# A change to a kernel

A Trainium2 kernel in raw Bass for eight cores. Each change is traced through the code before it is run; then its result is given, and at the end why.

## The inputs

From the reference program:

~~~python
kernel_name = 'mk_seq_postln_d1_jaxref_2048_8fdde7'
def setup_inputs(seed: int = 0):
    np.random.seed(seed)
    _w = jnp.asarray
    def _L0_attn_setup():
        import jax, jax.numpy as jnp
        import numpy as np
        import math
        H = 16
        DN = 128
        DR = 64
        DV = 128
        ROPE_BASE = 10000.0
        def _rope_cos_sin(seq_len, dim, dtype):
            inv_freq = 1.0 / ROPE_BASE ** (jnp.arange(0, dim, 2, dtype=jnp.float32) / dim)
            t = jnp.arange(seq_len, dtype=jnp.float32)
            freqs = t[:, None] * inv_freq[None, :]
            return (jnp.cos(freqs).astype(dtype), jnp.sin(freqs).astype(dtype))
        def _apply_rope(x, cos, sin):
            half = x.shape[-1] // 2
            x1, x2 = (x[..., :half], x[..., half:])
            c = cos[None, :, None, :]
            s = sin[None, :, None, :]
            return jnp.concatenate([x1 * c - x2 * s, x1 * s + x2 * c], axis=-1)
        key = jax.random.key(seed)
        ks = jax.random.split(key, 5)
        hidden = 2048
        B, S = (1, 2048)
        q_size = H * (DN + DR)
        v_size = H * DV
        std = 0.02
        return {'hidden_states': jax.random.normal(ks[0], (B, S, hidden), jnp.float32), 'Wq': jax.random.normal(ks[1], (q_size, hidden), jnp.float32) * std, 'Wk': jax.random.normal(ks[2], (q_size, hidden), jnp.float32) * std, 'Wv': jax.random.normal(ks[3], (v_size, hidden), jnp.float32) * std, 'Wo': jax.random.normal(ks[4], (hidden, v_size), jnp.float32) * std}
    _L0_attn_in = _L0_attn_setup()
    def _L0_ffn_setup():
        import jax, jax.numpy as jnp
        import numpy as np
        EPS = 1e-08
        def _quantize(w):
            gamma = jnp.mean(jnp.abs(w))
            return jnp.clip(jnp.round(w / (gamma + EPS)), -1.0, 1.0)
        def _bitlinear(x, w):
            return jnp.matmul(x, _quantize(w).T)
        key = jax.random.key(seed)
        k1, k2, k3, k4 = jax.random.split(key, 4)
        d, h = (2048, 5632)
        x = jax.random.normal(k1, (4, 2048, d), dtype=jnp.float32)
        w1 = jax.random.normal(k2, (h, d), dtype=jnp.float32)
        w2 = jax.random.normal(k3, (h, d), dtype=jnp.float32)
        w3 = jax.random.normal(k4, (d, h), dtype=jnp.float32)
        return {'x': x, 'w1': w1, 'w2': w2, 'w3': w3}
    _L0_ffn_in = _L0_ffn_setup()
    _d = {
        "L0_attn_hidden_states": _L0_attn_in["hidden_states"],
        "L0_attn_Wq": _L0_attn_in["Wq"],
        "L0_attn_Wk": _L0_attn_in["Wk"],
        "L0_attn_Wv": _L0_attn_in["Wv"],
        "L0_attn_Wo": _L0_attn_in["Wo"],
        "L0_ffn_w1": _L0_ffn_in["w1"],
        "L0_ffn_w2": _L0_ffn_in["w2"],
        "L0_ffn_w3": _L0_ffn_in["w3"],
    }
    _x0 = _d["L0_attn_hidden_states"]
    _d["L0_attn_hidden_states"] = jax.random.normal(jax.random.fold_in(jax.random.key(seed), 1), (2, 8192, 2048), dtype=_x0.dtype)
    del _x0
    return _d
~~~

## The kernel

This version passes the check below. Parts that the changes do not touch are left out, as marked.

~~~python
import math
from contextlib import ExitStack
import numpy as np
import concourse.bass as bass
import concourse.mybir as mybir
from concourse.bass_utils import run_bass_kernel_spmd
F32 = mybir.dt.float32
BF16 = mybir.dt.bfloat16
AF = mybir.ActivationFunctionType
ALU = mybir.AluOpType
AX = mybir.AxisListType
NCORE = 8
B, S, D = 2, 8192, 2048
H, DN, DR = 16, 128, 64
QK = H * (DN + DR)
FH = 5632
TOK = 2048
SC_NOPE = 1.0 / math.sqrt(128.0)
EPS_LN = 1e-5
GAMMA_EPS = 1e-8
W_NELEM = float(FH * D)
BASE = 16512
OUT_TOK = True
def rope_perm():
    perm = list(range(2048))
    for g in range(4):
        for i in range(4):
            perm += [2048 + (4 * g + i) * 64 + r for r in range(32)]
    for g in range(4):
        for i in range(4):
            perm += [2048 + (4 * g + i) * 64 + 32 + r for r in range(32)]
    return np.asarray(perm)
def rope_tables():
    inv_freq = (np.float32(1.0) / (np.float32(10000.0) ** (
        np.arange(0, DR, 2, dtype=np.float32) / np.float32(DR)))).astype(np.float32)
    t = np.arange(S, dtype=np.float32)
    freqs = t[:, None] * inv_freq[None, :]
    cos = np.cos(freqs).astype(np.float32)
    sin = np.sin(freqs).astype(np.float32)
    c2 = np.ascontiguousarray(np.tile(cos.T, (4, 1)))
    s2 = np.ascontiguousarray(np.tile(sin.T, (4, 1)))
    return c2, s2
class Mem:
    def __init__(self, nc):
        self.nc = nc
        self.top = BASE
        self.small()
        self.stage0 = self.top
        self.proj()
        self.top = self.stage0
        self.attn()
        self.top = self.stage0
        self.oproj()
        self.ffn()
    def put(self, name, cols, dtype, rows=128):
        size = cols * (4 if dtype == F32 else 2)
        off = (self.top + 31) // 32 * 32
        assert off + size <= 229344, (name, off, size)
        self.top = off + size
        return self.nc.alloc_sbuf_tensor_at(name, [rows, cols], dtype, offset=off)[:, :]
    def at(self, name, off, cols, dtype, rows=128):
        return self.nc.alloc_sbuf_tensor_at(name, [rows, cols], dtype, offset=off)[:, :]
    def small(self):
        self.ones_bf = self.put("ones_bf", 32, BF16)
        self.ones_f = self.put("ones_f", 1, F32)
        self.ones_row = self.put("ones_row", 128, F32, rows=1)
        self.nrow = self.put("nrow", 96, F32, rows=1)
        self.negmh = self.put("negmh", 16, F32)
        self.grow = self.put("grow", 4, F32, rows=1)
        self.gacc = self.put("gacc", 4, F32)
        self.thr = self.put("thr", 3, F32)
        self.negthr = self.put("negthr", 3, F32)
        self.eps = self.put("eps", 1, F32)
# ... lines 74 to 78 left out
    def proj(self):
        self.x = [self.put(f"x{i}", 8192, BF16) for i in range(4)]
        w0 = (self.top + 31) // 32 * 32
        self.w = self.put("w", 49152, BF16)
        self.wv = self.at("wv", w0, 32768, BF16)
# ... lines 84 to 88 left out
        self.rt2 = self.put("rt2", 512, F32)
        self.gt = [self.put(f"gt{i}", 2048, F32) for i in range(2)]
        self.gpart = self.put("gpart", NG, F32)
        self.nmx = self.put("nmx", NNORM, F32)
        self.nvals = self.put("nvals", 4 * NNORM, F32, rows=1)
        self.qred = self.put("qred", 20, F32, rows=1)
        self.kred = self.put("kred", 20, F32, rows=1)
    def attn(self):
        kn, kr, vh, qn, qr = [], [], [], [], []
        for i in range(2):
            kn.append(self.put(f"kn{i}", 8192, BF16))
            kr.append(self.put(f"kr{i}", 4096, BF16))
            vh.append(self.put(f"vh{i}", 8192, BF16))
            qn.append(self.put(f"qn{i}", 2048, BF16))
            qr.append(self.put(f"qr{i}", 2048, BF16))
            if i == 0:
                self.top += 16384
        self.kn, self.kr, self.vh, self.qn, self.qr = kn, kr, vh, qn, qr
        self.pt = [self.put(f"pt{i}", 1024, BF16) for i in range(4)]
        self.lacc = [self.put(f"lacc{i}", 1024, F32) for i in range(2)]
        self.lodd = self.put("lodd", 1024, F32)
        self.lrow = [self.put(f"lrow{i}", 512, F32, rows=1) for i in range(2)]
        self.lcol = [self.put(f"lcol{i}", 4, F32) for i in range(2)]
        self.rcol = [self.put(f"rcol{i}", 4, F32) for i in range(2)]
        self.rl = [self.put(f"rl{i}", 512, F32) for i in range(2)]
        self.attn_off = 229344 - 65536 - 64
        assert self.top <= self.attn_off, self.top
        self.attn_o = self.at("attn_o", self.attn_off, 32768, BF16)
    def oproj(self):
        self.wo = self.put("wo", 32768, BF16)
        self.y = [self.put(f"y{i}", 2048, F32) for i in range(2)]
        self.x1s = [self.put(f"x1s{i}", 2048, BF16) for i in range(2)]
        assert self.top <= self.stage0 + 32 + 90112
    def ffn(self):
        self.x1t = self.at("x1t", self.attn_off, 32768, BF16)
        self.yb = [self.at(f"yb{i}", self.attn_off + 8192 * i, 2048, F32) for i in range(8)]
        self.top = self.stage0
        self.h = self.put("h_sb", 45056, BF16)
        self.top = (self.top + 63) // 32 * 32
        w0 = self.top
        self.wf = [self.put(f"wf{i}", 2048, F32) for i in range(3)]
        w1 = self.top
        self.sgA = self.put("sgA", 2048, BF16)
        self.sgB = self.put("sgB", 2048, BF16)
        self.wq = [self.put(f"wq{i}", 2048, BF16) for i in range(4)]
        w2 = self.top
        self.sig = [self.put(f"sig{i}", 512, F32) for i in range(2)]
        self.xr = [self.at(f"xr{i}", w1 + 22528 + 1024 * i, 512, BF16) for i in range(2)]
        assert self.top <= self.attn_off, self.top
        self.w3 = [self.at("w3_0", w0, 11264, BF16), self.at("w3_1", w1, 11264, BF16)]
        assert w0 + 22528 <= w1 and w1 + 24576 <= w2
        self.yst = [self.at(f"yst{i}", w2 + 2048 * i, 512, F32) for i in range(2)]
SEMS = (
    ["init"]
    + [f"x_in{i}" for i in range(4)] + [f"w_in{i}" for i in range(24)] + ["tab_in0", "tab_in1"]
    + ["pe_chain", "act_evac", "dve_evac", "dve_rope", "sq_rope", "norm_mm", "norm_max", "norm_row", "norm_red"]
    + [f"k_out{i}" for i in range(6)] + [f"v_out{i}" for i in range(8)]
    + ["gt_in0", "gt_in1", "gamma_red", "gamma_acc", "gamma_pe", "gamma_act", "gamma_dve", "mh_dve", "mh_act"]
    + ["mh_pe", "mh_bc", "kq_in0", "kq_in1", "v_in0", "v_in1", "s_ready", "s_read", "l_acc", "av_mm",
       "l_col", "l_inv", "l_row", "l_bc", "o_evac"]
    + ["eye_in", "wo_in", "xo_in0", "xo_in1", "o_mm", "y3", "y3_bn", "y3_mv", "y3_ln", "y3_rs", "x1_norm", "x1_out0", "x1_out1", "xt_mm",
       "xt_ev"]
    + ["wf_in0", "wf_in1", "wf_in2", "sgn_act", "quant", "w3_sign", "w3_quant", "w3_out", "up_mm", "sig_act", "h_out", "w3_in0", "w3_in1", "xr_in0",
       "xr_in1", "dn_mm", "y4", "y4_out0", "y4_out1"] + [f"yb_in{i}" for i in range(8)]
    + ["y5", "y5_bn", "y5_mv", "y5_ln", "y5_rs", "y5_norm"] + [f"fin{i}" for i in range(8)]
)
GAMMA = [(i, name, r) for i, name in enumerate(("w1t", "w2t", "w3t")) for r in range(44)]
NG = len(GAMMA)
UNITS = [(1, quad, c) for quad in range(5) for c in range(4)] \
    + [(0, quad, c) for quad in range(5) for c in range(4)] \
    + [(0, quad, c) for c in range(4, 12) for quad in range(5)] \
    + [(0, quad, c) for quad in range(5) for c in range(12, 16)]
NNORM = len(UNITS)
VCHUNKS = list(range(12, 16)) + list(range(12))
GAMMA_UNIT0 = 10
def unit_tiles(quad):
    return (16, 20, 17, 21, 18, 22, 19, 23) if quad == 4 else tuple(range(4 * quad, 4 * quad + 4))
class ProjCount:
    def __init__(self):
        self.first, self.unit, self.evac = [], [], []
        self.act_after, self.pairs_after = [], []
        self.x_end, self.w_end = {}, {}
        act = pairs = 0
        for u, (q, quad, c) in enumerate(UNITS):
            self.first.append(len(self.unit))
            for j, tl in enumerate(unit_tiles(quad)):
                self.unit.append(u)
                if quad == 4:
                    pairs += j % 2
                    self.evac.append(("dve_evac", pairs if j % 2 else pairs + 1))
                else:
                    act += 1
                    self.evac.append(("act_evac", act))
                self.x_end[c] = self.w_end[(0 if q else 24) + tl] = len(self.unit)
            self.act_after.append(act)
            self.pairs_after.append(pairs)
        self.n_qk, self.act_qk = len(self.unit), act
        for i, c in enumerate(VCHUNKS):
            for _ in range(16):
                act += 1
                self.evac.append(("act_evac", act))
            self.x_end[c if c >= 12 else 16 + c] = self.n_qk + 16 * (i + 1)
        self.n = len(self.evac)
        self.act = act
P = ProjCount()
ROPE_UNITS = [u for u, (_, quad, _) in enumerate(UNITS) if quad == 4]
GAMMA_OF = {u: i for i, u in enumerate([u for u, (_, quad, _) in enumerate(UNITS) if quad < 4 and u >= GAMMA_UNIT0])}
GAMMA_V0 = len(GAMMA_OF)
def pe_proj(pe, m, s, pp):
    def norm(u):
        _, quad, _ = UNITS[u]
        b = 3072 + 512 * (u % 2)
        if quad == 4:
            pe.wait_ge(s["sq_rope"], P.pairs_after[u])
        else:
            pe.wait_ge(s["act_evac"], P.act_after[u])
        if u >= 2:
            pe.wait_ge(s["norm_max"], u - 1)
        for j in range(4):
            ps = pp[32 * j:32 * j + 32, b:b + 512]
            if quad == 4:
                ch = P.first[u] + 2 * j
                pe.matmul(ps, m.ones_bf, m.sqs[ch % 8], start=True, stop=False)
                mm = pe.matmul(ps, m.ones_bf, m.sqs[(ch + 1) % 8], start=False, stop=True)
            else:
                mm = pe.matmul(ps, m.ones_bf, m.sqs[(P.first[u] + j) % 8], start=True, stop=True)
        mm.then_inc(s["norm_mm"], 1)
    for u, (q, quad, c) in enumerate(UNITS):
        x = m.x[c % 4]
        if quad == 0 and (q or c >= 4):
            pe.wait_ge(s[f"x_in{c % 4}"], 16 * (c // 4 + 1))
        for j, tl in enumerate(unit_tiles(quad)):
            ch = P.first[u] + j
            if c == 0:
                pe.wait_ge(s[f"w_in{tl}"], 16 if q else 32)
            if ch >= 6:
                name, value = P.evac[ch - 6]
                pe.wait_ge(s[name], value)
            b = 512 * (ch % 6)
            for f in range(16):
                mm = pe.matmul(pp[:, b:b + 512], m.w[:, tl * 2048 + f * 128:tl * 2048 + f * 128 + 128],
                               x[:, f * 512:(f + 1) * 512], start=(f == 0), stop=(f == 15))
            mm.then_inc(s["pe_chain"], 1)
            if j == 1 and u:
                norm(u - 1)
    for i, c in enumerate(VCHUNKS):
        x = m.x[c % 4]
        if c < 12:
            pe.wait_ge(s[f"x_in{c % 4}"], 16 * (c // 4 + 5))
        for dvc in range(4):
            if i == 0:
                pe.wait_ge(s[f"w_in{4 * dvc}"], 48)
            for tb in range(4):
                ch = P.n_qk + 16 * i + 4 * dvc + tb
                name, value = P.evac[ch - 6]
                pe.wait_ge(s[name], value)
                b = 512 * (ch % 6)
                for f in range(16):
                    mm = pe.matmul(pp[:, b:b + 512], x[:, f * 512 + tb * 128:f * 512 + tb * 128 + 128],
                                   m.wv[:, dvc * 8192 + f * 512:dvc * 8192 + f * 512 + 512],
                                   start=(f == 0), stop=(f == 15))
                mm.then_inc(s["pe_chain"], 1)
            if i == 0 and dvc == 0:
                norm(NNORM - 1)
            if i == 15 and dvc == 2:
                pe.wait_ge(s["gamma_acc"], 3)
                pe.wait_ge(s["norm_max"], NNORM)
                pe.matmul(pp[0:1, 3072:3076], m.ones_f, m.gacc, start=True, stop=True).then_inc(s["gamma_pe"], 1)
    pe.wait_ge(s["gamma_dve"], 1)
    pe.matmul(pp[:, 3584:3587], m.ones_row, m.grow[0:1, 0:3], start=True, stop=True).then_inc(s["gamma_pe"], 1)
NQB = 64
SUM_AT = 6
KQ_DMAS = 10
def tile_slot(QB, t):
    return QB * 32 + t + (QB - (1 if t < SUM_AT else 0) if QB else 0)
def sum_slot(QB):
    return tile_slot(QB + 1, SUM_AT) - 1 if QB + 1 < NQB else tile_slot(QB, 31) + 1
def sum_count(QB, t):
    return QB * 33 + t + 1
def pe_attn(pe, m, s, pp):
    pe.wait_ge(s["mh_dve"], 3)
    pe.wait_ge(s["gamma_act"], 2)
    pe.matmul(pp[:, 3072:3088], m.ones_row, m.nrow[0:1, 72:88], start=True, stop=True).then_inc(s["mh_pe"], 1)
    def av(QB, t):
        h = QB // 4
        pe.wait_ge(s["s_read"], tile_slot(QB, t) + 1)
        if t == 0:
            pe.wait_ge(s[f"v_in{h % 2}"], 16 * (h // 2 + 1))
            if QB == 0:
                pe.wait_ge(s["mh_bc"], 1)
            if QB >= 2:
                pe.wait_ge(s["o_evac"], QB - 1)
        g = QB * 32 + t
        b = 3072 + 512 * (QB % 2)
        vh, pt = m.vh[h % 2], m.pt[g % 4]
        pe.matmul(pp[:, b:b + 512], vh[:, t * 128:(t + 1) * 128], pt[:, 0:512], start=(t == 0), stop=False)
        pe.matmul(pp[:, b:b + 512], vh[:, (t + 32) * 128:(t + 33) * 128], pt[:, 512:1024],
                  start=False, stop=(t == 31)).then_inc(s["av_mm"], 1)
    def row_sum(QB):
        sl = sum_slot(QB)
        b = 1024 * (sl % 3)
        pe.wait_ge(s["s_read"], sl - 2)
        pe.wait_ge(s["l_acc"], sum_count(QB, 32))
        la = m.lacc[QB % 2]
        pe.matmul(pp[0:1, b:b + 512], m.ones_f, la[:, 0:512], start=True, stop=False)
        pe.matmul(pp[0:1, b:b + 512], m.ones_f, la[:, 512:1024], start=False, stop=True).then_inc(s["s_ready"], 1)
    for QB in range(NQB):
        h, q0 = QB // 4, (QB % 4) * 512
        kn, kr, qn = m.kn[h % 2], m.kr[h % 2], m.qn[h % 2]
        qr = m.qr[h % 2]
        if QB % 4 == 0:
            pe.wait_ge(s[f"kq_in{h % 2}"], KQ_DMAS * 16 * (h // 2 + 1))
        for t in range(0, 32, 2):
            if QB and t == SUM_AT:
# ... lines 303 to 313 left out
            for x in range(2):
                sl = tile_slot(QB, t + x)
                b = 1024 * (sl % 3)
                for half in range(2):
                    k0 = (t + x + 32 * half) * 128
                    mm = pe.matmul(pp[:, b + 512 * half:b + 512 * half + 512], kn[:, k0:k0 + 128], qn[:, q0:q0 + 512],
                                   start=False, stop=True)
                mm.then_inc(s["s_ready"], 1)
            if t >= 2:
                av(QB, t - 2)
# ... lines 324 to 330 left out
def pe_oproj(pe, m, s, pp):
    for tb in range(16):
        pe.wait_ge(s["o_evac"], 61 + tb // 4)
        for j in range(4):
            c = tb * 4 + j
            if tb == 0:
                pe.wait_ge(s["s_read"], sum_slot(NQB - 1) + 1)
                pe.wait_ge(s["wo_in"], 64)
            else:
                pe.wait_ge(s["y3"], c - 3)
            for h in range(16):
                mm = pe.matmul(pp[:, 512 * j:512 * j + 512], m.attn_o[:, h * 2048 + tb * 128:h * 2048 + tb * 128 + 128],
                               m.wo[:, h * 2048 + j * 512:h * 2048 + j * 512 + 512], start=(h == 0), stop=(h == 15))
            mm.then_inc(s["o_mm"], 1)
            if j == 2 and tb:
                pe_turn(pe, m, s, pp, tb - 1)
def pe_turn(pe, m, s, pp, tb):
# ... lines 348 to 351 left out
    for j in range(4):
        if tb:
            pe.wait_ge(s["xt_ev"], 4 * tb + j - 3)
        for i in range(4):
            k = 4 * j + i
            mm = pe.matmul(pp[:, 2048 + 512 * j + 128 * i:2048 + 512 * j + 128 * i + 128],
                           m.x1s[tb % 2][:, k * 128:(k + 1) * 128], m.eye, start=True, stop=True)
        mm.then_inc(s["xt_mm"], 1)
def pe_ffn(pe, m, s, pp):
    for fh in range(2):
        for o in range(22):
            go = fh * 22 + o
            pe.wait_ge(s["quant"], 2 * (go + 1))
            for tc in range(4):
                u = 4 * go + tc
                b = 1024 * (u % 4)
                if u >= 4:
                    pe.wait_ge(s["h_out"], u - 3)
                else:
                    pe.wait_ge(s["xt_ev"], (16, 32, 62, 64)[tc])
                    pe.wait_ge(s["y3"], 64)
                if fh == 1 and o == 0:
                    pe.wait_ge(s["y4"], 64)
                for x in range(2):
                    wq = m.wq[(2 * go + x) % 4]
                    for f in range(16):
                        mm = pe.matmul(pp[:, b + 512 * x:b + 512 * x + 512], wq[:, f * 128:(f + 1) * 128],
                                       m.x1t[:, f * 2048 + tc * 512:f * 2048 + tc * 512 + 512],
                                       start=(f == 0), stop=(f == 15))
                mm.then_inc(s["up_mm"], 1)
                if u == 0:
                    pe_turn(pe, m, s, pp, 15)
        pe.wait_ge(s["h_out"], 88 * (fh + 1))
        if fh == 0:
            for j in range(4):
                pe.wait_ge(s[f"w3_in{j % 2}"], 16 * (j // 2 + 1))
                for tb in range(16):
# ... lines 389 to 391 left out
                    pe_down(pe, m, s, pp, c, tb, m.w3[j % 2])
        else:
            for hf in range(2):
                for j in range(4):
# ... lines 396 to 402 left out
def pe_down(pe, m, s, pp, c, tb, w3):
    b = 512 * (c % 8)
    for f in range(22):
        mm = pe.matmul(pp[:, b:b + 512], m.h[:, f * 2048 + tb * 128:f * 2048 + tb * 128 + 128],
                       w3[:, f * 512:(f + 1) * 512], start=(f == 0), stop=(f == 21))
    mm.then_inc(s["dn_mm"], 1)
def act_proj(act, m, s, pp):
    for u, (q, quad, c) in enumerate(UNITS):
        if quad == 4:
            continue
        for j in range(4):
            ch = P.first[u] + j
            ps = pp[:, 512 * (ch % 6):512 * (ch % 6) + 512]
            act.wait_ge(s["pe_chain"], ch + 1)
            if ch >= 6:
                act.wait_ge(s[f"k_out{ch % 6}"], 16 * (ch // 6))
                if P.evac[ch - 6][0] == "dve_evac":
                    act.wait_ge(s["sq_rope"], P.evac[ch - 6][1])
            if q:
                act.mul(out=m.kst[ch % 6], in_=ps, mul=SC_NOPE)
            else:
                act.copy(out=m.kst[ch % 6], in_=ps)
            if ch >= 8:
                act.wait_ge(s["norm_mm"], P.unit[ch - 8] + 1)
            act.activation(out=m.sqs[ch % 8], in_=ps, func=AF.Square, scale=SC_NOPE if q else 1.0).then_inc(
                s["act_evac"], 1)
    for i in range(16):
        v = m.vst[i % 2].rearrange("p (h k d) -> p h k d", h=16, k=4)
        for dvc in range(4):
            if i >= 2:
                act.wait_ge(s[f"v_out{4 * (i % 2) + dvc}"], 16 * (i // 2))
            for tb in range(4):
                ch = P.n_qk + 16 * i + 4 * dvc + tb
                act.wait_ge(s["pe_chain"], ch + 1)
                act.copy(out=v[:, 4 * dvc:4 * dvc + 4, tb, :],
                         in_=pp[:, 512 * (ch % 6):512 * (ch % 6) + 512].rearrange("p (h d) -> p h d", h=4)).then_inc(
                    s["act_evac"], 1)
        if i == 2:
            act.wait_ge(s["mh_dve"], 2)
            act.activation(out=m.nrow[0:1, 72:88], in_=m.nrow[0:1, 72:88], func=AF.Ln).then_inc(s["mh_act"], 1)
            act.wait_ge(s["mh_act"], 1)
            act.activation(out=m.nrow[0:1, 72:88], in_=m.nrow[0:1, 72:88], func=AF.Exp, scale=0.5).then_inc(
                s["mh_act"], 1)
    act.wait_ge(s["gamma_pe"], 1)
    act.copy(out=m.grow, in_=pp[0:1, 3072:3076]).then_inc(s["gamma_act"], 1)
    act.wait_ge(s["gamma_pe"], 2)
    act.copy(out=m.thr, in_=pp[:, 3584:3587]).then_inc(s["gamma_act"], 1)
def act_attn(act, m, s, pp):
    act.wait_ge(s["mh_pe"], 1)
    act.copy(out=m.negmh, in_=pp[:, 3072:3088]).then_inc(s["mh_bc"], 1)
    act.wait_ge(s["mh_bc"], 1)
    def row_sum(QB):
        sl = sum_slot(QB)
        act.wait_ge(s["s_ready"], sl + 1)
        if QB >= 2:
            act.wait_ge(s["l_col"], 16 * (QB - 1))
        act.copy(out=m.lrow[QB % 2], in_=pp[0:1, 1024 * (sl % 3):1024 * (sl % 3) + 512]).then_inc(s["s_read"], 1)
    for QB in range(NQB):
        h = QB // 4
        for t in range(32):
            if QB and t == SUM_AT:
                row_sum(QB - 1)
            g = QB * 32 + t
            sl = tile_slot(QB, t)
            b = 1024 * (sl % 3)
            act.wait_ge(s["s_ready"], sl + 1)
            if g >= 4:
                act.wait_ge(s["av_mm"], g - 3)
                act.wait_ge(s["l_acc"], sum_count((g - 4) // 32, (g - 4) % 32))
            act.activation(out=m.pt[g % 4], in_=pp[:, b:b + 1024], func=AF.Exp, bias=m.negmh[:, h:h + 1],
                           scale=1.0).then_inc(s["s_read"], 1)
    row_sum(NQB - 1)
def act_oproj(act, m, s, pp):
    def turn(tb):
        for j in range(4):
            act.wait_ge(s["xt_mm"], 4 * tb + j + 1)
            act.copy(out=m.x1t.rearrange("p (k n) -> p k n", k=16)[:, 4 * j:4 * j + 4, tb * 128:(tb + 1) * 128],
                     in_=pp[:, 2048 + 512 * j:2560 + 512 * j].rearrange("p (k n) -> p k n", k=4)).then_inc(
                s["xt_ev"], 1)
# ... lines 482 to 491 left out
def act_rstd(act, m, s, y, tb):
    act.wait_ge(s[y + "_mv"], tb + 1)
    if tb >= 2:
        act.wait_ge(s["x1_norm" if y == "y3" else "y5_norm"], tb - 1)
    elif y == "y5":
        act.wait_ge(s["x1_norm"], 16)
    act.activation(out=m.lnv[tb % 2], in_=m.mv[tb % 2][:, 1:2], func=AF.Ln, bias=m.eps).then_inc(s[y + "_ln"], 1)
    act.wait_ge(s[y + "_ln"], tb + 1)
    act.activation(out=m.rstd[tb % 2], in_=m.lnv[tb % 2], func=AF.Exp, scale=-0.5).then_inc(s[y + "_rs"], 1)
def act_sign(act, m, s, n):
    x, o = n % 2, n // 2
    act.wait_ge(s[f"wf_in{x}"], 16 * (o + 1))
    if n:
        act.wait_ge(s["quant"], n)
    if x == 0 and o:
        act.wait_ge(s["w3_out"], 16 * o)
    act.sign(out=m.sgA, in_=m.wf[x], bias=m.negthr[:, x:x + 1])
    act.sign(out=m.sgB, in_=m.wf[x], bias=m.thr[:, x:x + 1]).then_inc(s["sgn_act"], 1)
def act_sign3(act, m, s, o):
    act.wait_ge(s["wf_in2"], 16 * (o + 1))
    act.wait_ge(s["quant"], 2 * (o + 1))
    act.sign(out=m.sgA, in_=m.wf[2], bias=m.negthr[:, 2:3])
    act.sign(out=m.sgB, in_=m.wf[2], bias=m.thr[:, 2:3]).then_inc(s["w3_sign"], 1)
def act_ffn(act, m, s, pp):
    for fh in range(2):
# ... lines 517 to 538 left out
def dve_proj(dve, m, s, pp):
    def norm_max(u):
        q, quad, c = UNITS[u]
        col = quad * 4 + c if q else 20 + quad * 16 + c
        dve.wait_ge(s["norm_mm"], u + 1)
        dve.tensor_reduce(out=m.nmx[:, col:col + 1], in_=pp[:, 3072 + 512 * (u % 2):3584 + 512 * (u % 2)], axis=AX.X,
                          op=ALU.max).then_inc(s["norm_max"], 1)
    def gamma(gi):
        dve.wait_ge(s[f"gt_in{gi % 2}"], 16 * (gi // 2 + 1))
        dve.tensor_reduce(out=m.gpart[:, gi:gi + 1], in_=m.gt[gi % 2], axis=AX.X, op=ALU.add,
                          apply_absolute_value=True).then_inc(s["gamma_red"], 1)
    def rope(u, n_unit):
        for i in range(4):
# ... lines 552 to 558 left out
            q1, q2 = m.sqs[ch % 8], m.sqs[(ch + 1) % 8]
            dve.wait_ge(s["pe_chain"], ch + 2)
            if i == 0:
                dve.wait_ge(s[f"tab_in{n_unit % 2}"], 32 * (n_unit // 2 + 1))
            for x in (ch, ch + 1):
                dve.wait_ge(s[f"k_out{x % 6}"], 16 * (x // 6))
            if n:
                dve.wait_ge(s["dve_evac"], n)
# ... lines 567 to 597 left out
    dve.tensor_scalar(out=m.nrow[0:1, 72:88], in0=m.nrow[0:1, 72:88], scalar1=-1.0, scalar2=60.0,
                      op0=ALU.mult, op1=ALU.add).then_inc(s["mh_dve"], 1)
    dve.wait_ge(s["gamma_act"], 1)
    dve.tensor_scalar(out=m.grow, in0=m.grow, scalar1=0.5 / W_NELEM, scalar2=GAMMA_EPS * 0.5,
                      op0=ALU.mult, op1=ALU.add).then_inc(s["gamma_dve"], 1)
    dve.wait_ge(s["gamma_act"], 2)
    dve.tensor_scalar(out=m.negthr, in0=m.thr, scalar1=-1.0, scalar2=None, op0=ALU.mult).then_inc(s["gamma_dve"], 1)
def dve_bound(dve, m, s):
    v = m.nvals.rearrange("a (j n) -> a j n", j=4)
# ... lines 607 to 613 left out
    for g in range(4):
        for red, at in ((m.kred, 40), (m.qred, 56)):
            mh = dve.tensor_scalar(out=m.nrow[0:1, at + 4 * g:at + 4 * g + 4],
                                   in0=red.rearrange("a (j q) -> a q j", j=4)[:, g, :],
                                   scalar1=red[0:1, 5 * g + 4:5 * g + 5], scalar2=None, op0=ALU.add)
    mh.then_inc(s["mh_dve"], 1)
    dve.wait_ge(s["mh_dve"], 1)
    dve.tensor_tensor(out=m.nrow[0:1, 72:88], in0=m.nrow[0:1, 40:56], in1=m.nrow[0:1, 56:72],
                      op=ALU.mult).then_inc(s["mh_dve"], 1)
INV_AT = 14
EVAC_AT = 22
def dve_attn(dve, m, s, pp):
    def invert(QB):
        dve.wait_ge(s["l_col"], 16 * (QB + 1))
        if QB >= 2:
            dve.wait_ge(s["l_row"], 16 * (QB - 1))
        dve.reciprocal(out=m.rcol[QB % 2], in_=m.lcol[QB % 2]).then_inc(s["l_inv"], 1)
    def evacuate(QB):
        h, q0 = QB // 4, (QB % 4) * 512
        b = 3072 + 512 * (QB % 2)
        dve.wait_ge(s["l_bc"], 16 * (QB + 1))
        dve.wait_ge(s["av_mm"], 32 * (QB + 1))
        dve.tensor_tensor(out=m.attn_o[:, h * 2048 + q0:h * 2048 + q0 + 512], in0=pp[:, b:b + 512], in1=m.rl[QB % 2],
                          op=ALU.mult).then_inc(s["o_evac"], 1)
# ... lines 638 to 688 left out
def dve_quant(dve, m, s, n):
    dve.wait_ge(s["sgn_act"], n + 1)
    if n >= 4:
        dve.wait_ge(s["up_mm"], 4 * (n // 2 - 1))
    dve.tensor_tensor(out=m.wq[n % 4], in0=m.sgA, in1=m.sgB, op=ALU.add).then_inc(s["quant"], 1)
def dve_quant3(dve, m, s, o):
    dve.wait_ge(s["w3_sign"], o + 1)
    dve.tensor_tensor(out=m.sgA, in0=m.sgA, in1=m.sgB, op=ALU.add).then_inc(s["w3_quant"], 1)
def dve_ffn(dve, m, s, pp):
# ... lines 698 to 725 left out
    for hf in range(2):
        for j in range(4):
            for i in range(8):
# ... lines 729 to 737 left out
                if hf:
                    dve.wait_ge(s["y5_mv"], i + 1)
                else:
                    dve.wait_ge(s["y3_mv"], 16)
                dve.bn_stats(out=m.bst[i][:, 6 * j:6 * j + 6], in_=y[:, sl]).then_inc(s["y5_bn"], 1)
                if j == 3:
# ... lines 744 to 749 left out
                    dve.tensor_scalar(out=y, in0=y, scalar1=mv[:, 0:1], scalar2=rs, op0=ALU.subtract,
                                      op1=ALU.mult).then_inc(s["y5_norm"], 1)
def pool_init(pool, m, s):
    for t, v in ((m.ones_bf, 1.0), (m.ones_f, 1.0), (m.ones_row, 1.0), (m.eps, EPS_LN), (m.gacc, 0.0), (m.nrow, 0.0)):
        pool.memset(t, v).then_inc(s["init"], 1)
def pool_proj(pool, m, s, d):
    def x(n):
        c = n % 16
        if n >= 4:
            pool.wait_ge(s["pe_chain"], P.x_end[n - 4])
        pool.dma_start(out=m.x[c % 4], in_=d["xc"][c * 128:(c + 1) * 128, :]).then_inc(s[f"x_in{c % 4}"], 16)
    def w(n):
        tl = n % 24
        if n >= 24:
            pool.wait_ge(s["pe_chain"], P.w_end[n - 24])
        pool.dma_start(out=m.w[:, tl * 2048:(tl + 1) * 2048],
                       in_=d["wqt" if n < 24 else "wkt"][tl * 128:(tl + 1) * 128, :]).then_inc(s[f"w_in{tl}"], 16)
    for q in range(4):
        w(4 * q)
        if q == 0:
            x(0)
        w(4 * q + 1)
        w(4 * q + 2)
        if q and q < 4:
            x(q)
        w(4 * q + 3)
    for n in list(range(16, 24)) + list(range(24, 40)) + [24 + tl for tl in unit_tiles(4)]:
        w(n)
    for n in range(4, 16):
        x(n)
    for dvc in range(4):
        pool.wait_ge(s["pe_chain"], P.w_end[24 + 4 * dvc + 3])
        pool.dma_start(out=m.wv[:, dvc * 8192:(dvc + 1) * 8192], in_=d["wvt"][dvc * 128:(dvc + 1) * 128, :]).then_inc(
            s[f"w_in{4 * dvc}"], 16)
    for n in range(16, 28):
        x(n)
def pool_oproj(pool, m, s, d):
    pool.dma_start(out=m.eye, in_=d["eye"]).then_inc(s["eye_in"], 16)
    pool.wait_ge(s["s_ready"], tile_slot(0, 0) + 1)
    for q in (3, 0, 1, 2):
        if q == 0:
            pool.wait_ge(s["av_mm"], 32 * 60)
        pool.dma_start(out=m.wo[:, q * 8192:(q + 1) * 8192].rearrange("p (c n) -> p c n", c=4),
                       in_=d["wot"][q * 512:(q + 1) * 512, :].rearrange("(c p) n -> p c n", p=128)).then_inc(
            s["wo_in"], 16)
def wait_proj_stores(e, s):
    for i in range(6):
        e.wait_ge(s[f"k_out{i}"], 16 * (P.n_qk // 6))
    for i in range(8):
        e.wait_ge(s[f"v_out{i}"], 16 * 8)
def sp_proj(sp, m, s, d):
    def gamma(gi):
        _, name, r = GAMMA[gi]
        if gi >= 2:
            sp.wait_ge(s["gamma_red"], gi - 1)
        sp.dma_start(out=m.gt[gi % 2], in_=d[name][r * 128:(r + 1) * 128, :]).then_inc(s[f"gt_in{gi % 2}"], 16)
    def tables(n):
        q, _, c = UNITS[ROPE_UNITS[n]]
        for i, name in enumerate(("cscq", "cssq") if q else ("csc", "css")):
            sp.dma_start(out=m.tab[n % 2][:, 512 * i:512 * i + 512], in_=d[name][:, c * 512:(c + 1) * 512]).then_inc(
                s[f"tab_in{n % 2}"], 16)
    tables(0)
    tables(1)
    for u, (q, quad, c) in enumerate(UNITS):
        dst = d["qscr" if q else "kscr"]
        if u in GAMMA_OF:
            gamma(GAMMA_OF[u])
        for j, tl in enumerate(unit_tiles(quad)):
            ch = P.first[u] + j
            name, value = P.evac[ch]
            sp.wait_ge(s[name], value)
            sp.dma_start(out=dst[tl * 128:(tl + 1) * 128, c * 512:(c + 1) * 512], in_=m.kst[ch % 6]).then_inc(
                s[f"k_out{ch % 6}"], 16)
        if quad == 4 and ROPE_UNITS.index(u) + 2 < len(ROPE_UNITS):
            tables(ROPE_UNITS.index(u) + 2)
    for i, c in enumerate(VCHUNKS):
        v = m.vst[i % 2].rearrange("p (h n) -> p h n", h=16)
        for dvc in range(4):
            n = 4 * i + dvc
            if GAMMA_V0 + n < NG:
                gamma(GAMMA_V0 + n)
            sp.wait_ge(s["act_evac"], P.act_qk + 4 * (n + 1))
            sp.dma_start(out=d["vscr"][dvc * 512:(dvc + 1) * 512, c * 512:(c + 1) * 512].rearrange(
                "(h p) n -> p h n", p=128), in_=v[:, 4 * dvc:4 * dvc + 4, :]).then_inc(s[f"v_out{4 * (i % 2) + dvc}"], 16)
            if n == 1:
                sp.wait_ge(s["norm_max"], NNORM)
                for j in range(4):
                    sp.dma_start(out=m.nvals[0:1, NNORM * j:NNORM * (j + 1)], in_=m.nmx[32 * j:32 * j + 1, :]).then_inc(
                        s["norm_row"], 16)
def sp_attn(sp, m, s, d):
    def head(h):
        p = h % 2
        cb = 2048 + (h // 4) * 128 + (h % 4) * 32
        kq = s[f"kq_in{p}"]
        if h >= 2:
            sp.wait_ge(s["s_ready"], tile_slot(4 * (h - 2) + 3, 31) + 1)
        sp.dma_start(out=m.qn[p], in_=d["qscr"][h * 128:(h + 1) * 128, :]).then_inc(kq, 16)
        for r in (0, 64):
            sp.dma_start(out=m.qr[p][r:r + 32, :], in_=d["qscr"][cb:cb + 32, :]).then_inc(kq, 16)
            sp.dma_start(out=m.qr[p][r + 32:r + 64, :], in_=d["qscr"][cb + 512:cb + 544, :]).then_inc(kq, 16)
        sp.dma_start(out=m.kn[p], in_=d["kscr"][h * 128:(h + 1) * 128, :]).then_inc(kq, 16)
        for r, k0 in ((0, 0), (64, 4096)):
            sp.dma_start(out=m.kr[p][r:r + 32, :], in_=d["kscr"][cb:cb + 32, k0:k0 + 4096]).then_inc(kq, 16)
            sp.dma_start(out=m.kr[p][r + 32:r + 64, :], in_=d["kscr"][cb + 512:cb + 544, k0:k0 + 4096]).then_inc(kq, 16)
        if h >= 2:
            sp.wait_ge(s["av_mm"], 128 * (h - 1))
        sp.dma_start(out=m.vh[p], in_=d["vscr"][h * 128:(h + 1) * 128, :]).then_inc(s[f"v_in{p}"], 16)
    wait_proj_stores(sp, s)
    sp.wait_ge(s["pe_chain"], P.n)
    sp.wait_ge(s["gamma_acc"], 3)
    sp.wait_ge(s["mh_dve"], 2)
    head(0)
    head(1)
    for QB in range(NQB):
        sp.wait_ge(s["s_read"], sum_slot(QB) + 1)
        sp.dma_start(out=m.lcol[QB % 2], in_=m.lrow[QB % 2]).then_inc(s["l_col"], 16)
        sp.wait_ge(s["l_inv"], QB + 1)
        row = d["rscr"][QB % 2:QB % 2 + 1, :]
        sp.dma_start(out=row.rearrange("a (p n) -> (a p) n", n=4), in_=m.rcol[QB % 2]).then_inc(s["l_row"], 16)
        sp.wait_ge(s["l_row"], 16 * (QB + 1))
        if QB >= 2:
            sp.wait_ge(s["o_evac"], QB - 1)
        sp.dma_start(out=m.rl[QB % 2], in_=row.broadcast_to([128, 512])).then_inc(s["l_bc"], 16)
        if QB % 4 == 3 and QB // 4 + 2 < 16:
            head(QB // 4 + 2)
def sp_oproj(sp, m, s, d):
    def load(tb):
        sp.dma_start(out=m.y[tb % 2], in_=d["xo"][tb * 128:(tb + 1) * 128, :]).then_inc(s[f"xo_in{tb % 2}"], 16)
# ... lines 878 to 883 left out
        sp.dma_start(out=d["x1scr"][tb * 128:(tb + 1) * 128, :], in_=m.x1s[tb % 2]).then_inc(s[f"x1_out{tb % 2}"], 16)
# ... lines 885 to 889 left out
def sp_wf(sp, m, s, d, o):
    for x, name in enumerate(("w1t", "w2t", "w3t")):
        if o:
            sp.wait_ge(s["w3_sign" if x == 2 else "sgn_act"], o if x == 2 else 2 * o - 1 + x)
        sp.dma_start(out=m.wf[x], in_=d[name][o * 128:(o + 1) * 128, :]).then_inc(s[f"wf_in{x}"], 16)
def sp_w3q(sp, m, s, d, o):
    sp.wait_ge(s["w3_quant"], o + 1)
    r0, f = o // 22 * 512, o % 22
    sp.dma_start(out=d["w3qg"][r0:r0 + 512, f * 512:(f + 1) * 512].rearrange("(j p) n -> p j n", p=128),
                 in_=m.sgA.rearrange("p (j n) -> p j n", j=4)).then_inc(s["w3_out"], 16)
def sp_w3(sp, m, s, d, fh, j, p):
    sp.dma_start(out=m.w3[p % 2], in_=d["w3qg"][(fh * 4 + j) * 128:(fh * 4 + j + 1) * 128, :]).then_inc(
        s[f"w3_in{p % 2}"], 16)
def sp_ffn(sp, m, s, d):
    def xr(c):
        j, tb = c // 16, c % 16
        sp.dma_start(out=m.xr[c % 2], in_=d["x1scr"][tb * 128:(tb + 1) * 128, j * 512:(j + 1) * 512]).then_inc(
            s[f"xr_in{c % 2}"], 16)
    def yb(tb):
        sp.dma_start(out=m.yb[tb % 8], in_=d["y2scr"][tb * 128:(tb + 1) * 128, :]).then_inc(s[f"yb_in{tb % 8}"], 16)
# ... lines 910 to 917 left out
    sp.wait_ge(s["up_mm"], 88)
    sp.wait_ge(s["quant"], 44)
    xr(0)
    xr(1)
# ... lines 922 to 931 left out
        sp.dma_start(out=d["y2scr"][tb * 128:(tb + 1) * 128, j * 512:(j + 1) * 512], in_=m.yst[c % 2]).then_inc(
            s[f"y4_out{c % 2}"], 16)
# ... lines 934 to 944 left out
    for tb in range(2):
        yb(tb)
    sp.wait_ge(s["quant"], 88)
    sp_w3(sp, m, s, d, 1, 1, 5)
    for tb in range(2, 8):
# ... lines 950 to 965 left out
def build_program():
    nc = bass.Bass("TRN2", target_bir_lowering=False)
    d = {}
    for name, shape in (("xc", [16 * 128, 16 * 512]), ("xo", [TOK, D]), ("eye", [128, 128]), ("wqt", [QK, D]), ("wkt", [QK, D]), ("wvt", [512, 4 * D]),
                        ("wot", [D, D]), ("w1t", [FH, D]), ("w2t", [FH, D]), ("w3t", [FH, D]), ("csc", [128, S]),
                        ("css", [128, S]), ("cscq", [128, TOK]), ("cssq", [128, TOK])):
        d[name] = nc.dram_tensor(name, shape, F32, kind="ExternalInput").ap()
    d["out"] = nc.dram_tensor("out", [TOK, D], F32, kind="ExternalOutput").ap()
    for name, shape, dt in (("kscr", [QK, S], BF16), ("vscr", [H * 128, S], BF16), ("qscr", [QK, TOK], BF16),
                            ("w3qg", [8 * 128, 22 * 512], BF16), ("x1scr", [TOK, D], BF16), ("y2scr", [TOK, D], F32),
                            ("rscr", [2, 512], F32)):
        d[name] = nc.dram_tensor(name, shape, dt, kind="Internal").ap()
    m = Mem(nc)
    with ExitStack() as stack:
        pp = stack.enter_context(nc.psum_tensor("pp", [128, 4096], F32))[:, :]
        s = {name: stack.enter_context(nc.semaphore(name)) for name in SEMS}
        with nc.Block() as block:
            @block.tensor
            def _(pe):
                pe.wait_ge(s["init"], 6)
                pe_proj(pe, m, s, pp)
                pe_attn(pe, m, s, pp)
                pe_oproj(pe, m, s, pp)
                pe_ffn(pe, m, s, pp)
            @block.scalar
            def _(act):
                act.wait_ge(s["init"], 6)
                act_proj(act, m, s, pp)
                act_attn(act, m, s, pp)
                act_oproj(act, m, s, pp)
                act_ffn(act, m, s, pp)
            @block.vector
            def _(dve):
                dve.wait_ge(s["init"], 6)
                dve_proj(dve, m, s, pp)
                dve_attn(dve, m, s, pp)
                dve_oproj(dve, m, s, pp)
                dve_ffn(dve, m, s, pp)
            @block.gpsimd
            def _(pool):
                pool_init(pool, m, s)
                pool_proj(pool, m, s, d)
                pool_oproj(pool, m, s, d)
            @block.sync
            def _(sp):
                sp_proj(sp, m, s, d)
                sp_attn(sp, m, s, d)
                sp_oproj(sp, m, s, d)
                sp_ffn(sp, m, s, d)
# ... lines 1015 to 1019 left out
    wqt, wkt = (np.ascontiguousarray(np.asarray(w, np.float32).T[:, perm].reshape(16, 128, 24, 128).transpose(
        2, 1, 0, 3)).reshape(QK, D) for w in (L0_attn_Wq, L0_attn_Wk))
# ... lines 1022 to 1044 left out
def kernel(L0_attn_hidden_states, L0_attn_Wq, L0_attn_Wk, L0_attn_Wv,
           L0_attn_Wo, L0_ffn_w1, L0_ffn_w2, L0_ffn_w3):
    in_maps = make_inputs(L0_attn_hidden_states, L0_attn_Wq, L0_attn_Wk,
                          L0_attn_Wv, L0_attn_Wo, L0_ffn_w1, L0_ffn_w2, L0_ffn_w3)
    nc = build_program()
    res = run_bass_kernel_spmd(nc, in_maps, core_ids=list(range(NCORE)))
    out = np.empty((B, S, D), dtype=np.float32)
    for c in range(NCORE):
        b, oq = c // 4, c % 4
        out[b, oq * TOK:(oq + 1) * TOK, :] = res.results[c]["out"]
    return out
~~~

## The check

Each version is built for the chip and then run in the instruction-level simulator with its race detector on. The run must end, and the outputs must be finite and agree with the reference within bounds. A version can fail by a data race, a semaphore race, a deadlock, NaN or inf, wrong values, a read of memory that it has not written, or a refusal by the build. The simulator fills memory that was never written with NaN and refuses most reads of bytes that still belong to an earlier tile.

## Change 1, to the kernel above

~~~diff
--- before.py
+++ after.py
@@ -95,12 +95,13 @@
         self.kred = self.put("kred", 20, F32, rows=1)
     def attn(self):
         kn, kr, vh, qn, qr = [], [], [], [], []
+        self.top = (self.top + 31) // 32 * 32
         for i in range(2):
             kn.append(self.put(f"kn{i}", 8192, BF16))
             kr.append(self.put(f"kr{i}", 4096, BF16))
-            vh.append(self.put(f"vh{i}", 8192, BF16))
             qn.append(self.put(f"qn{i}", 2048, BF16))
             qr.append(self.put(f"qr{i}", 2048, BF16))
+            vh.append(self.put(f"vh{i}", 8192, BF16))
             if i == 0:
                 self.top += 16384
         self.kn, self.kr, self.vh, self.qn, self.qr = kn, kr, vh, qn, qr
@@ -141,6 +142,7 @@
 SEMS = (
     ["init"]
     + [f"x_in{i}" for i in range(4)] + [f"w_in{i}" for i in range(24)] + ["tab_in0", "tab_in1"]
+    + [f"start{i}" for i in range(4)]
     + ["pe_chain", "act_evac", "dve_evac", "dve_rope", "sq_rope", "norm_mm", "norm_max", "norm_row", "norm_red"]
     + [f"k_out{i}" for i in range(6)] + [f"v_out{i}" for i in range(8)]
     + ["gt_in0", "gt_in1", "gamma_red", "gamma_acc", "gamma_pe", "gamma_act", "gamma_dve", "mh_dve", "mh_act"]
@@ -160,7 +162,7 @@
     + [(0, quad, c) for quad in range(5) for c in range(12, 16)]
 NNORM = len(UNITS)
 VCHUNKS = list(range(12, 16)) + list(range(12))
-GAMMA_UNIT0 = 10
+GAMMA_UNIT0 = 6
 def unit_tiles(quad):
     return (16, 20, 17, 21, 18, 22, 19, 23) if quad == 4 else tuple(range(4 * quad, 4 * quad + 4))
 class ProjCount:
@@ -213,14 +215,24 @@
             else:
                 mm = pe.matmul(ps, m.ones_bf, m.sqs[(P.first[u] + j) % 8], start=True, stop=True)
         mm.then_inc(s["norm_mm"], 1)
+    for f in range(16):
+        if f % 4 == 0:
+            pe.wait_ge(s[f"start{f // 4}"], 80)
+        for tl in range(4):
+            mm = pe.matmul(pp[:, 512 * tl:512 * tl + 512], m.w[:, tl * 2048 + f * 128:tl * 2048 + f * 128 + 128],
+                           m.x[0][:, f * 512:(f + 1) * 512], start=(f == 0), stop=(f == 15))
+            if f == 15:
+                mm.then_inc(s["pe_chain"], 1)
     for u, (q, quad, c) in enumerate(UNITS):
+        if u == 0:
+            continue
         x = m.x[c % 4]
         if quad == 0 and (q or c >= 4):
-            pe.wait_ge(s[f"x_in{c % 4}"], 16 * (c // 4 + 1))
+            pe.wait_ge(s[f"x_in{c % 4}"], 16 * (c // 4 + (1 if c % 4 else 0)))
         for j, tl in enumerate(unit_tiles(quad)):
             ch = P.first[u] + j
             if c == 0:
-                pe.wait_ge(s[f"w_in{tl}"], 16 if q else 32)
+                pe.wait_ge(s[f"w_in{tl}"], (16 if q else 32) - (16 if tl < 4 else 0))
             if ch >= 6:
                 name, value = P.evac[ch - 6]
                 pe.wait_ge(s[name], value)
@@ -234,10 +246,10 @@
     for i, c in enumerate(VCHUNKS):
         x = m.x[c % 4]
         if c < 12:
-            pe.wait_ge(s[f"x_in{c % 4}"], 16 * (c // 4 + 5))
+            pe.wait_ge(s[f"x_in{c % 4}"], 16 * (c // 4 + (5 if c % 4 else 4)))
         for dvc in range(4):
             if i == 0:
-                pe.wait_ge(s[f"w_in{4 * dvc}"], 48)
+                pe.wait_ge(s[f"w_in{4 * dvc}"], 48 if dvc else 32)
             for tb in range(4):
                 ch = P.n_qk + 16 * i + 4 * dvc + tb
                 name, value = P.evac[ch - 6]
@@ -250,12 +262,16 @@
                 mm.then_inc(s["pe_chain"], 1)
             if i == 0 and dvc == 0:
                 norm(NNORM - 1)
-            if i == 15 and dvc == 2:
+            if i == 15 and dvc == 0:
                 pe.wait_ge(s["gamma_acc"], 3)
                 pe.wait_ge(s["norm_max"], NNORM)
                 pe.matmul(pp[0:1, 3072:3076], m.ones_f, m.gacc, start=True, stop=True).then_inc(s["gamma_pe"], 1)
-    pe.wait_ge(s["gamma_dve"], 1)
-    pe.matmul(pp[:, 3584:3587], m.ones_row, m.grow[0:1, 0:3], start=True, stop=True).then_inc(s["gamma_pe"], 1)
+            if i == 15 and dvc == 1:
+                pe.wait_ge(s["gamma_dve"], 1)
+                pe.matmul(pp[:, 3584:3587], m.ones_row, m.grow[0:1, 0:3], start=True, stop=True).then_inc(
+                    s["gamma_pe"], 1)
+                pe.wait_ge(s["mh_dve"], 3)
+                pe.matmul(pp[:, 3072:3088], m.ones_row, m.nrow[0:1, 72:88], start=True, stop=True).then_inc(s["mh_pe"], 1)
 NQB = 64
 SUM_AT = 6
 KQ_DMAS = 10
@@ -266,9 +282,7 @@
 def sum_count(QB, t):
     return QB * 33 + t + 1
 def pe_attn(pe, m, s, pp):
-    pe.wait_ge(s["mh_dve"], 3)
     pe.wait_ge(s["gamma_act"], 2)
-    pe.matmul(pp[:, 3072:3088], m.ones_row, m.nrow[0:1, 72:88], start=True, stop=True).then_inc(s["mh_pe"], 1)
     def av(QB, t):
         h = QB // 4
         pe.wait_ge(s["s_read"], tile_slot(QB, t) + 1)
@@ -361,7 +375,6 @@
     for fh in range(2):
         for o in range(22):
             go = fh * 22 + o
-            pe.wait_ge(s["quant"], 2 * (go + 1))
             for tc in range(4):
                 u = 4 * go + tc
                 b = 1024 * (u % 4)
@@ -373,6 +386,8 @@
                 if fh == 1 and o == 0:
                     pe.wait_ge(s["y4"], 64)
                 for x in range(2):
+                    if tc == 0:
+                        pe.wait_ge(s["quant"], 2 * go + x + 1)
                     wq = m.wq[(2 * go + x) % 4]
                     for f in range(16):
                         mm = pe.matmul(pp[:, b + 512 * x:b + 512 * x + 512], wq[:, f * 128:(f + 1) * 128],
@@ -437,19 +452,21 @@
                 act.copy(out=v[:, 4 * dvc:4 * dvc + 4, tb, :],
                          in_=pp[:, 512 * (ch % 6):512 * (ch % 6) + 512].rearrange("p (h d) -> p h d", h=4)).then_inc(
                     s["act_evac"], 1)
+            if i == 15 and dvc == 0:
+                act.wait_ge(s["gamma_pe"], 1)
+                act.copy(out=m.grow, in_=pp[0:1, 3072:3076]).then_inc(s["gamma_act"], 1)
+            if i == 15 and dvc == 1:
+                act.wait_ge(s["gamma_pe"], 2)
+                act.copy(out=m.thr, in_=pp[:, 3584:3587]).then_inc(s["gamma_act"], 1)
+                act.wait_ge(s["mh_pe"], 1)
+                act.copy(out=m.negmh, in_=pp[:, 3072:3088]).then_inc(s["mh_bc"], 1)
         if i == 2:
             act.wait_ge(s["mh_dve"], 2)
             act.activation(out=m.nrow[0:1, 72:88], in_=m.nrow[0:1, 72:88], func=AF.Ln).then_inc(s["mh_act"], 1)
             act.wait_ge(s["mh_act"], 1)
             act.activation(out=m.nrow[0:1, 72:88], in_=m.nrow[0:1, 72:88], func=AF.Exp, scale=0.5).then_inc(
                 s["mh_act"], 1)
-    act.wait_ge(s["gamma_pe"], 1)
-    act.copy(out=m.grow, in_=pp[0:1, 3072:3076]).then_inc(s["gamma_act"], 1)
-    act.wait_ge(s["gamma_pe"], 2)
-    act.copy(out=m.thr, in_=pp[:, 3584:3587]).then_inc(s["gamma_act"], 1)
 def act_attn(act, m, s, pp):
-    act.wait_ge(s["mh_pe"], 1)
-    act.copy(out=m.negmh, in_=pp[:, 3072:3088]).then_inc(s["mh_bc"], 1)
     act.wait_ge(s["mh_bc"], 1)
     def row_sum(QB):
         sl = sum_slot(QB)
@@ -764,16 +781,18 @@
             pool.wait_ge(s["pe_chain"], P.w_end[n - 24])
         pool.dma_start(out=m.w[:, tl * 2048:(tl + 1) * 2048],
                        in_=d["wqt" if n < 24 else "wkt"][tl * 128:(tl + 1) * 128, :]).then_inc(s[f"w_in{tl}"], 16)
-    for q in range(4):
-        w(4 * q)
-        if q == 0:
-            x(0)
-        w(4 * q + 1)
-        w(4 * q + 2)
-        if q and q < 4:
-            x(q)
-        w(4 * q + 3)
-    for n in list(range(16, 24)) + list(range(24, 40)) + [24 + tl for tl in unit_tiles(4)]:
+    for f in range(4):
+        for tl in range(4):
+            pool.dma_start(out=m.w[:, tl * 2048 + f * 512:tl * 2048 + f * 512 + 512],
+                           in_=d["wqt"][tl * 128:(tl + 1) * 128, f * 512:(f + 1) * 512]).then_inc(s[f"start{f}"], 16)
+        pool.dma_start(out=m.x[0][:, f * 2048:(f + 1) * 2048], in_=d["xc"][0:128, f * 2048:(f + 1) * 2048]).then_inc(
+            s[f"start{f}"], 16)
+    x(1)
+    for n in range(4, 8):
+        w(n)
+    x(2)
+    x(3)
+    for n in list(range(8, 24)) + list(range(24, 40)) + [24 + tl for tl in unit_tiles(4)]:
         w(n)
     for n in range(4, 16):
         x(n)
@@ -836,29 +855,40 @@
                 for j in range(4):
                     sp.dma_start(out=m.nvals[0:1, NNORM * j:NNORM * (j + 1)], in_=m.nmx[32 * j:32 * j + 1, :]).then_inc(
                         s["norm_row"], 16)
+            if i == 15 and dvc == 0:
+                sp.wait_ge(s["v_out0"], 16 * 8)
+                sp.wait_ge(s["v_out4"], 16 * 8)
+                sp_values(sp, m, s, d, 0)
+        if i == 13:
+            for k in range(6):
+                sp.wait_ge(s[f"k_out{k}"], 16 * (P.n_qk // 6))
+            sp_keys(sp, m, s, d, 0)
+def sp_keys(sp, m, s, d, h):
+    p = h % 2
+    cb = 2048 + (h // 4) * 128 + (h % 4) * 32
+    kq = s[f"kq_in{p}"]
+    sp.dma_start(out=m.qn[p], in_=d["qscr"][h * 128:(h + 1) * 128, :]).then_inc(kq, 16)
+    for r in (0, 64):
+        sp.dma_start(out=m.qr[p][r:r + 32, :], in_=d["qscr"][cb:cb + 32, :]).then_inc(kq, 16)
+        sp.dma_start(out=m.qr[p][r + 32:r + 64, :], in_=d["qscr"][cb + 512:cb + 544, :]).then_inc(kq, 16)
+    sp.dma_start(out=m.kn[p], in_=d["kscr"][h * 128:(h + 1) * 128, :]).then_inc(kq, 16)
+    for r, k0 in ((0, 0), (64, 4096)):
+        sp.dma_start(out=m.kr[p][r:r + 32, :], in_=d["kscr"][cb:cb + 32, k0:k0 + 4096]).then_inc(kq, 16)
+        sp.dma_start(out=m.kr[p][r + 32:r + 64, :], in_=d["kscr"][cb + 512:cb + 544, k0:k0 + 4096]).then_inc(kq, 16)
+def sp_values(sp, m, s, d, h):
+    sp.dma_start(out=m.vh[h % 2], in_=d["vscr"][h * 128:(h + 1) * 128, :]).then_inc(s[f"v_in{h % 2}"], 16)
 def sp_attn(sp, m, s, d):
     def head(h):
-        p = h % 2
-        cb = 2048 + (h // 4) * 128 + (h % 4) * 32
-        kq = s[f"kq_in{p}"]
         if h >= 2:
             sp.wait_ge(s["s_ready"], tile_slot(4 * (h - 2) + 3, 31) + 1)
-        sp.dma_start(out=m.qn[p], in_=d["qscr"][h * 128:(h + 1) * 128, :]).then_inc(kq, 16)
-        for r in (0, 64):
-            sp.dma_start(out=m.qr[p][r:r + 32, :], in_=d["qscr"][cb:cb + 32, :]).then_inc(kq, 16)
-            sp.dma_start(out=m.qr[p][r + 32:r + 64, :], in_=d["qscr"][cb + 512:cb + 544, :]).then_inc(kq, 16)
-        sp.dma_start(out=m.kn[p], in_=d["kscr"][h * 128:(h + 1) * 128, :]).then_inc(kq, 16)
-        for r, k0 in ((0, 0), (64, 4096)):
-            sp.dma_start(out=m.kr[p][r:r + 32, :], in_=d["kscr"][cb:cb + 32, k0:k0 + 4096]).then_inc(kq, 16)
-            sp.dma_start(out=m.kr[p][r + 32:r + 64, :], in_=d["kscr"][cb + 512:cb + 544, k0:k0 + 4096]).then_inc(kq, 16)
+        sp_keys(sp, m, s, d, h)
         if h >= 2:
             sp.wait_ge(s["av_mm"], 128 * (h - 1))
-        sp.dma_start(out=m.vh[p], in_=d["vscr"][h * 128:(h + 1) * 128, :]).then_inc(s[f"v_in{p}"], 16)
+        sp_values(sp, m, s, d, h)
     wait_proj_stores(sp, s)
     sp.wait_ge(s["pe_chain"], P.n)
     sp.wait_ge(s["gamma_acc"], 3)
     sp.wait_ge(s["mh_dve"], 2)
-    head(0)
     head(1)
     for QB in range(NQB):
         sp.wait_ge(s["s_read"], sum_slot(QB) + 1)
~~~

### Trace

1. Hunks in order.
- `Mem.attn`: aligns top; order becomes kn, kr, qn, qr, vh.
- SEMS: adds start0..3.
- `GAMMA_UNIT0` 10 to 6: moves gamma loads earlier.
- `pe_proj`: unit 0 becomes an f-outer loop over banks 0-3; x_in and w_in counts change.
- `pe_proj` tail: gamma and mh matmuls move into i=15, dvc 0 and 1 (banks 6, 7).
- `pe_attn`: drops the mh wait and matmul.
- `pe_ffn`: quant wait split per x.
- `act_proj`/`act_attn`: grow, thr and negmh copies move into i=15.
- `pool_proj`: first loads split into quarters.
- `sp_proj`/`sp_attn`: head 0 keys load after i=13, values after i=15 dvc 0.

2. Are the start counts right? Pool issues, for each f, four `m.w` pieces and one `m.x[0]` piece: 5 x 16 = 80, and PE waits `start{f // 4}` for 80 at f=0, 4, 8, 12. Only the full total is waited on. The piece tl*2048+f*512, 512 wide, holds four 128-column blocks; the x piece holds four 512-column blocks. Both match what PE reads at those f. They are casting DMAs from the GpSimd queue, which the Trainium skill's DMA page requires. The four groups lie in four different banks, so each `start=(f == 0)` clears only its own. pe_chain goes 1..4 in tile order, equal to ch+1. Closed.

3. Do the x_in0 counts hold? x(0) no longer increments it. x(4), x(8), x(12), x(16), x(20), x(24) give 16, 32, 48, 64, 80, 96. The waits are c=4: 16, c=8: 32, c=12: 48; in V, c=0: 64, c=4: 80, c=8: 96. They agree. x_in1 is unchanged: c=1 waits 16.

4. w_in for tl<4: the first increment now comes from the K weights, 16, against (32)-16=16; V at dvc 0 waits w_in0 for 32 (K then wv); w_in4 still waits 48. Unit 4, the first with tl 4..7, waits 16 from `w(4)`. These close as well.

5. Does the early head 0 load overwrite live bytes? Relative to stage0: kn0 0-16384, kr0 to 24576, qn0 to 28672, qr0 to 32768, vh0 to 49152. x0 and x1 are the first 32768 bytes, x2 the next 16384. Keys are issued after i=13, whose last SP wait is act_evac for n=55. VCHUNKS[12]=8 uses x0 and VCHUNKS[13]=9 uses x1; i=14 uses x2, i=15 uses x3. The evacuations imply those matmuls finished, and x(24), x(25) are the last loads there. Values go after i=15 dvc 0 evacuates, so x2 is dead too. kn1 starts at 65536 as before, loaded after `pe_chain` P.n.

6. Is the DRAM data landed? Keys wait every k_out for 16*80, all 480 chunks. Head 0 values are rows 0-127 of vscr, written by dvc 0 stores, on v_out0 (even i) and v_out4 (odd i), each waited to 128. Yes.

7. Could the moved gamma chain deadlock? GAMMA_V0 is 74, so the last gamma load is at n=57, in i=14, before PE's i=15 dvc 0 wait on gamma_acc. ACT takes grow after dvc 0, DVE makes mh_dve 3 and then gamma_dve 1, PE takes both after dvc 1; ACT then takes thr and negmh. PE's dvc 1 chains need evacuations only up to early dvc 0. No cycle in printed lines; the DVE gamma loop is left out. The mh matmul into bank 6 follows ACT's grow read through gamma_act 1 and gamma_dve 1. The norm_max wait for NNORM covers the older reads of banks 6 and 7.

8. `pe_ffn`: at tc=0 x=0 waits 2go+1, x=1 waits 2go+2; each wq is waited before use and later tc follow in order. Closed.

9. What orders the first score matmuls after ACT's last V copies? P.n_qk = 480, P.n = 736. In the V loop PE waits only `P.evac[ch - 6]`, so at ch 735 it has seen the copy of 729. Copies of 730..735, in banks 4, 5, 0, 1, 2, 3, are not covered. Slot 0 writes banks 0 and 1 (ch 732, 733), slot 1 banks 2 and 3 (ch 734, 735), slot 2 banks 4 and 5.

10. The waits PE now meets before slot 0: `pe.wait_ge(s["gamma_act"], 2)` and `kq_in0` for 160. Formerly ACT issued the second gamma_act after its whole V loop, so that wait covered every copy; head 0 keys also came after `wait_proj_stores`. Now gamma_act 2 is issued after i=15 dvc 1, when ACT has copied through ch 727, and kq_in0 is fed after i=13. Neither implies copies 730..735. `mh_bc` is only waited in av, and it too is raised after dvc 1; v_in0 follows dvc 0.

11. Does another line close it? Lines 303-313 of pe_attn, which open the tile loop, are left out. Their visible surroundings need room there for the row_sum call and the kr matmuls with start=True; a slot wait of the `s_read` kind cannot cover slots 0-2, since s_read counts attention reads only. `P.act` is defined but has no printed use, so an unseen act_evac wait cannot be excluded. On printed lines nothing orders the pair.

12. Is it also close in time? ACT copies ch 735 from bank 3 once PE finishes it, while PE goes straight on to slots 0 and 1. Bank 3 is reached after a few matmuls. The Trainium skill's PSUM page says the hardware does not arbitrate a TensorE write against a ScalarE read in one bank and quadrant; it raises an error and the reader gets wrong data.

13. Later writes of pt: ACT's pt0 at 114688 lies in wv dvc 3, but ACT waits s_ready, which follows the V matmuls on PE, whose matmuls complete in order. attn_o waits on l_bc, issued after all stores. Closed.

14. Weighing: counts, addresses and the gamma chain hold. The remaining fault is PSUM banks 0-5: score matmuls of slots 0-2 are no longer ordered after ACT's copies of ch 730-735. The forecast is a data race there, with the reservation that pe_attn is partly left out.

Verdict before the run: it fails with a data race (chance of passing: 22 in 100).

### Result

The version failed with a data race.

~~~text
PsumBankConflict: PSUM bank conflict (core 0): PE WRITE(pp) and the earlier Activation READ(pp) both use PSUM bank 0, partitions 0-31, and nothing orders them: the earlier instruction is Activation instruction #898 and engine PE is only synchronized with Activation instructions through #895.
Prior Instruction I-42722 : ACT TensorCopy out=[dt.bfloat16@vst1_75_set+6144:[[8192, 128], [512, 4], [1, 128]]] in=[dt.float32@pp_set:[[4096, 128], [1, 512]]]  update:S[act_evac]++1
Current Instruction I-13435 :  PE Matmult out=[dt.float32@pp_set:[[4096, 128], [1, 512]]] in=[dt.bfloat16@qr0_104_set:[[2048, 64], [1, 512]], dt.bfloat16@kr0_102_set:[[4096, 64], [1, 128]]] start_tensor_calc=True stop_tensor_calc=False tile_size=(64, 128) tile_position=(0, 0) 
~~~

## Trying a fix

Step 9 found this fault. Activation #898 reads bank 0 into `vst1` at offset 6144: i=15, dvc 3, tb 0, ch 732. PE's synchronization through #895 is its wait for ch 729. The current PE write, from `qr0` and `kr0`, is slot 0's. `gamma_act` 2 now precedes ch 730..735's copies.

~~~diff
--- before.py
+++ after.py
@@ -284,4 +284,5 @@
 def pe_attn(pe, m, s, pp):
     pe.wait_ge(s["gamma_act"], 2)
+    pe.wait_ge(s["act_evac"], P.act)
     def av(QB, t):
         h = QB // 4
~~~

`P.act` is 320 + 256 = 576, the count after the copy of ch 735, so one wait orders slots 0 to 2 after every copy in banks 0 to 5. ACT reaches that count using only projection work, so no cycle arises. The early loads and the moved matmuls stay. The risk left is a second fault in the left-out lines or in the early head 0 loads, which the first stop may have hidden. Chance of passing: 88 in 100.

The patched version passed the check.

The run confirms that the wait for `act_evac` 576 orders the score matmuls after ACT's last copies, and that no second fault was hidden; the patched version was not run on a chip. The patch cures the fault. It gives up a small overlap: slot 0 needs the copies only through ch 733, yet it waits for 734 and 735 too, which a separate wait before slot 1 would avoid.

## Why change 1 failed

The deciding rule is in the Trainium skill's PSUM page: accesses by two different engines, here a TensorE write and a ScalarE read, to one PSUM bank and quadrant must be ordered. Nothing exempts a pair that comes from different phases of the kernel.

In the passing kernel the thr copy stood after ACT's whole V loop, so `pe.wait_ge(s["gamma_act"], 2)` covered every V copy, and head 0's keys came after `wait_proj_stores`.

On a chip the order is equally missing. The same page says the hardware does not arbitrate: it raises an error and the reader gets wrong data. Whether a given run on a chip overlaps the two accesses was not tested.

The trace in hindsight. Steps 9 and 10 decided it, and both hold.

Recounted: 480 QK chains, 736 in all, 74 gamma loads before V so the last at n=57, kn1 at 65536, pt0 at 114688, x_in0 up to 96.

Step 11 rested on left-out lines of `pe_attn`; the message settles that no unseen wait orders this pair. Step 7's DVE gamma loop is also left out; the patched version keeps that chain and ended its run. Step 12's closeness in time is an estimate that no run measured. The trace named no second fault, and the patched version, which passed, showed none.

To carry over. When an instruction that signals another engine is moved earlier in its engine's stream, list every wait on that signal and recount which of that engine's reads and writes it still covers. Here a ring of six banks left the last six evacuations to the `gamma_act` and `kq_in0` waits before slot 0.
